# A change to a kernel

A Trainium2 kernel in Tile for eight cores. Each change is traced through the code before it is run; then its result is given, and at the end why.

## The reference

~~~python
import numpy as np
import jax
import jax.numpy as jnp
def _softmax(x, axis=-1):
    return jax.nn.softmax(x, axis=axis)
def _gelu(x):
    return jax.nn.gelu(x, approximate=True)
def _silu(x):
    return jax.nn.silu(x)
def _sigmoid(x):
    return jax.nn.sigmoid(x)
def _layernorm(x, axis=-1, eps=1e-5):
    m = jnp.mean(x, axis=axis, keepdims=True)
    v = jnp.var(x, axis=axis, keepdims=True)
    return (x - m) / jnp.sqrt(v + eps)
def _scatter_add(tgt, idx, src, axis=0):
    return tgt.at[idx].add(src)
def _segment_sum(src, seg, n):
    return jax.ops.segment_sum(src, seg, n)
kernel_name = 'mk_rec_standalone_d1_rec_572006'
def setup_float32(seed: int = 0):
    np.random.seed(seed)
    _w = jnp.asarray
    def _rec_inputs():
        import jax
        import jax.numpy as jnp
        _rk = jax.random.key(0)
        r_x = -0.000520686 + 1.00062 * jax.random.normal(jax.random.fold_in(_rk, 1), (1024, 512), jnp.float32)
        return r_x
    r_x = _rec_inputs()
    def _L0_rec_setup():
        import jax, jax.numpy as jnp
        import numpy as np
        FEATURE_SIZE = 512
        MODEL_SIZE = 512
        EMBEDDING_SIZE = 64
        BATCH = 4096
        key = jax.random.key(0)
        k_x, k_w, k_lw, k_lb = jax.random.split(key, 4)
        x = jax.random.normal(k_x, (BATCH, FEATURE_SIZE), dtype=jnp.float32)
        weight = jax.random.uniform(k_w, (EMBEDDING_SIZE, FEATURE_SIZE, MODEL_SIZE), dtype=jnp.float32)
        bound = 1.0 / np.sqrt(FEATURE_SIZE)
        lin_w = jax.random.uniform(k_lw, (MODEL_SIZE, FEATURE_SIZE), dtype=jnp.float32, minval=-bound, maxval=bound)
        lin_b = jax.random.uniform(k_lb, (MODEL_SIZE,), dtype=jnp.float32, minval=-bound, maxval=bound)
        return {'x': x, 'weight': weight, 'lin_w': lin_w, 'lin_b': lin_b}
    _L0_rec_all = _L0_rec_setup()
    _L0_rec_in = {k: v for k, v in _L0_rec_all.items() if k in ('weight', 'lin_w', 'lin_b', )}
    del _L0_rec_all
    return {
        "r_x": r_x,
        "L0_rec_weight": _L0_rec_in["weight"],
        "L0_rec_lin_w": _L0_rec_in["lin_w"],
        "L0_rec_lin_b": _L0_rec_in["lin_b"],
    }
def reference_float32(r_x, L0_rec_weight, L0_rec_lin_w, L0_rec_lin_b):
    import jax
    import jax.numpy as jnp
    def _L0_rec_ref(x, weight, lin_w, lin_b):
        import jax, jax.numpy as jnp
        import numpy as np
        FEATURE_SIZE = 512
        MODEL_SIZE = 512
        EMBEDDING_SIZE = 64
        BATCH = 4096
        out_lin = x @ lin_w.T + lin_b
        xv = jnp.einsum('bf,efm->bem', x, weight)
        zp = jnp.einsum('bf,efm->bem', jnp.square(x), jnp.square(weight))
        interaction = 0.5 * jnp.sum(jnp.square(xv) - zp, axis=1)
        return out_lin + interaction
    y = _L0_rec_ref(r_x, L0_rec_weight, L0_rec_lin_w, L0_rec_lin_b)
    return y
def setup_inputs():
    return {k: jnp.asarray(v).astype(jnp.bfloat16) for k, v in setup_float32(0).items()}
def reference(**inputs):
    out = reference_float32(**{k: v.astype(jnp.float32) for k, v in inputs.items()})
    return jax.tree.map(lambda v: v.astype(jnp.bfloat16), out)
~~~

## The kernel

This version passes the check below.

~~~python
from concourse import mybir
from concourse.masks import make_identity
BF = mybir.dt.bfloat16
F32 = mybir.dt.float32
ALU = mybir.AluOpType
ACTF = mybir.ActivationFunctionType
ENG = mybir.EngineType
M = 64
E = 64
NB = 8
EC = 8
NC = E // EC
WP = ((4, 5), (6, 7), (2, 3))
W_READY = (13200, 15100, 17100, 18700, 20300, 21900, 23500, 25100)
def input_shard_spec():
    ax = ("core_a", "core_b", "hbm")
    return {
        "L0_rec_weight": (None, None, ax),
        "L0_rec_lin_w": (ax, None),
        "L0_rec_lin_b": (ax,),
    }
def kernel(tc, ins, outs):
    nc = tc.nc
    x, w, lw, lb = (ins[k] for k in ("r_x", "L0_rec_weight", "L0_rec_lin_w", "L0_rec_lin_b"))
    out = outs[0]
    with (
        tc.sbuf_pool(name="const", bufs=1) as cp,
        tc.sbuf_pool(name="work", bufs=3) as wp,
        tc.sbuf_pool(name="squares", bufs=10) as gp,
        tc.sbuf_pool(name="mid", bufs=6) as mp,
        tc.sbuf_pool(name="w2", bufs=5) as qp,
        tc.psum_pool(name="ps", bufs=7) as pp,
        tc.psum_pool(name="ps1", bufs=1) as pp1,
    ):
        ident = cp.tile([128, 128], BF, name="ident")
        half = cp.tile([128, 128], BF, name="half")
        zt = cp.tile([128, 256], BF, name="zt")
        xb = [cp.tile([128, 512], BF, name=f"xb{t}") for t in range(NB)]
        wt = [cp.tile([128, EC, 4, M], BF, name=f"wt{k}") for k in range(NC)]
        tw = [[cp.tile([128, EC, 2, M], BF, name=f"tw{g}_{i}") for i in range(4)] for g in range(len(WP))]
        lwn = cp.tile([M, 512], BF, name="lwn")
        bias = cp.tile([128, M], BF, name="bias")
        xT = [cp.tile([128, 4, 128], BF, name=f"xT{t}") for t in range(NB)]
        x2T = [cp.tile([128, 4, 128], BF, name=f"x2T{t}") for t in range(NB)]
        sx = [[cp.tile([128, 2, 128], BF, name=f"sx{i}_{j}") for j in range(4)] for i in range(NB // 2)]
        lwT = cp.tile([128, 4, M], BF, name="lwT")
        s2 = cp.tile([128, 4, M], BF, name="s2")
        wacc = cp.tile([128, 4 * M], F32, name="wacc")
        xp = [cp.tile([128, 4, 128], BF, name=f"xp{t}") for t in range(NB // 2)]
        accb = cp.tile([128, 4, M], BF, name="accb")
        r2 = cp.tile([128, NB, M], F32, name="r2")
        res = cp.tile([128, NB, M], BF, name="res")
        every = cp.tile([128, NB, 8, M], BF, name="every")
        lz = pp1.tile([128, NB, M], F32, name="lz")
        tiny = cp.tile([128, 1], F32, name="tiny")
        V = nc.vector
        xv = x.rearrange("(t p) f -> t p f", p=128)
        def load_w(k, a, b):
            nc.sync.dma_start(
                out=wt[k][:, a:b].rearrange("p e c m -> p e (c m)"),
                in_=w[k * EC + a:k * EC + b].rearrange("e (p c) m -> p e (c m)", c=4),
            )
        def load_x(t):
            nc.sync.dma_start(out=xb[t][:], in_=xv[t])
        V.memset(zt[:], 0.0)
        V.memset(wacc[:], 0.0)
        def loads():
            load_x(0)
            load_w(0, 0, 2)
            load_w(0, 2, 4)
            load_x(1)
            load_w(0, 4, 8)
            load_x(2)
            load_w(1, 0, EC)
            load_x(3)
            for k in range(2, NC):
                load_w(k, 0, EC)
                if k == 3:
                    nc.sync.dma_start(out=lwn[:], in_=lw[:, :])
                    nc.sync.dma_start(out=bias[:], in_=lb[None, :].to_broadcast([128, M]))
            for t in range(4, NB):
                load_x(t)
        make_identity(nc, ident[:])
        nc.gpsimd.tensor_scalar_mul(half[:], ident[:], 0.5)
        clk = {"pe": 11800.0, "dve": 11800.0, "act": 11800.0, "pool": 12300.0, "dma": 27300.0}
        chains = []
        later = []
        STEAL = 400.0
        room = [450.0]
        LAT = 200.0
        DEP = 127.0
        class Chain:
            def __init__(self, ops, ready, gate, prio):
                self.ops, self.ready, self.gate, self.prio = list(ops), ready, gate, prio
            def one(self):
                eng, cost, fn, *more = self.ops.pop(0)
                start = max(clk[eng], self.ready)
                fn()
                clk[eng] = start + cost
                gap = more[0]() if more else DEP if self.ops and self.ops[0][0] == eng else LAT
                self.ready = clk[eng] + gap
                if not self.ops and self in chains:
                    chains.remove(self)
        def push(ops, ready=None, gate=None, prio=5):
            ch = Chain(ops, clk["pe"] if ready is None else ready, gate, prio)
            chains.append(ch)
            return ch
        def force(ch):
            while ch.ops:
                ch.one()
        def now(eng, run, cost, ready, fn):
            run(ready)
            fn()
            clk[eng] = max(clk[eng], ready) + cost
            return clk[eng]
        def dve_now(cost, ready, fn):
            return now("dve", lambda u: run_chains("dve", u - 150), cost, ready, fn)
        def act_now(cost, ready, fn):
            return now("act", run_act, cost, ready, fn)
        def run_chains(eng, until):
            while True:
                ok = [c for c in chains if c.ops[0][0] == eng and (c.gate is None or c.gate())]
                hit = [c for c in ok if c.ready <= clk[eng]]
                if hit:
                    ch = min(hit, key=lambda c: c.prio)
                elif ok:
                    ch = min(ok, key=lambda c: c.ready)
                if not ok or max(clk[eng], ch.ready) >= until:
                    if until > 1e8 or not spare(eng, until):
                        return
                    continue
                ch.one()
        def spare(eng, until):
            if eng == "pool":
                return until > clk[eng] and (w_half(eng) or xsq_one(eng))
            it = min(later, key=lambda c: c[0]) if later else None
            if it and max(clk["dve"], it[0]) < until - 300 and clk["act"] > max(clk["dve"], it[0]) + STEAL:
                later.remove(it)
                clk["dve"] = max(clk["dve"], it[0]) + 335
                it[1]("dve", clk["dve"])
                return True
            if x2c and max(clk["dve"], x2c[0][1]) < until - 335:
                return xsq_one("dve")
            return False
        def run_act(until):
            while True:
                it = min(later, key=lambda c: c[0]) if later else None
                start = max(clk["act"], it[0]) if it else until
                if start < until:
                    later.remove(it)
                    clk["act"] = start + 520
                    it[1]("act", clk["act"])
                elif not (until - clk["act"] > room[0] and until < 1e8 and w_half("act")):
                    return
        def tick(dt):
            clk["pe"] += dt
            run_act(clk["pe"])
            run_chains("dve", clk["pe"])
            run_chains("pool", clk["pe"])
        def drain():
            while later or chains:
                n = len(later) + sum(len(c.ops) for c in chains)
                run_act(1e9)
                run_chains("dve", 1e9)
                run_chains("pool", 1e9)
                assert n > len(later) + sum(len(c.ops) for c in chains)
        def dma_add(out_ap, in_ap, ns=728):
            def result():
                clk["dma"] = max(clk["dma"], clk["pool"] + 300) + ns
                return clk["dma"] + 1000 - clk["pool"]
            return ("pool", 540, lambda: nc.gpsimd.dma_start(out=out_ap, in_=in_ap, accum_op=ALU.add), result)
        def transpose_x(t):
            ps = pp.tile([128, 512], F32, name="mm")
            pt = ps[:].bitcast(BF)[:, 0:512].rearrange("p (c b) -> p c b", c=4)
            for c in range(4):
                nc.tensor.transpose(pt[:, c], xb[t][:].rearrange("b (p c) -> b c p", c=4)[:, c, :], ident[:])
            if t == 0:
                V.tensor_copy(xT[t][:, 0:2], pt[:, 0:2])
                V.tensor_copy(xT[t][:, 2:4], pt[:, 2:4])
            else:
                dve_now(331, clk["pe"] + LAT, lambda: V.tensor_copy(xT[t][:], pt))
            xsq(t, 12300 if t < 2 else clk["pe"] + 1000)
        def xsq(t, ready):
            x2c.append([t, ready])
        x2c = []
        def xsq_one(eng, always=False):
            start = max(clk[eng], clk["pe"] - 600)
            if not x2c or (start < x2c[0][1] and not always):
                return False
            t, ready = x2c.pop(0)
            (nc.gpsimd if eng == "pool" else V).tensor_mul(x2T[t][:], xT[t][:], xT[t][:])
            clk[eng] = max(start, ready) + (1107 if eng == "pool" else 335)
            return True
        def transpose_x_by_dma(t):
            def f():
                nc.gpsimd.tensor_copy(xp[t - 4][:], xb[t][:].rearrange("b (p c) -> b c p", c=4))
                nc.sync.dma_start_transpose(out=xT[t][:], in_=xp[t - 4][:].rearrange("b c p -> b (c p)"))
            return ("pool", 571, f, lambda: 2600)
        pend = {t: [] for t in range(NB)}
        first = {}
        done = [0] * NB
        def mms(t, k, dst, a=0, b=EC):
            for c in range(4):
                nc.tensor.matmul(dst, xT[t][:, c, :], wt[k][:, a:b, c, :], start=c == 0, stop=c == 3)
        class Group:
            def __init__(self):
                self.tile = gp.tile([128, 4, EC, M], BF, name="g")
                self.given = self.filled = 0
        def slot(t):
            if not pend[t] or pend[t][-1].given == 4:
                pend[t].append(Group())
            g = pend[t][-1]
            g.given += 1
            return g, g.tile[:, g.given - 1]
        def mark(t):
            done[t] += 1
        seen = {NB - 2: [], NB - 1: []}
        added = {NB - 2: 0, NB - 1: 0}
        def last_tiles(t, ap, ready):
            got = seen[t]
            got.append(ap)
            n = len(got)
            acc = got[0]
            def add(src):
                V.tensor_add(acc, acc, src)
                added[t] += 1
            if t == NB - 2 and n > 1:
                push([("dve", 335, lambda: add(ap))], ready + LAT, lambda: added[t] == n - 2, 2)
            elif n == 2:
                push([("dve", 335, lambda: add(ap))], ready + LAT)
            elif n in (4, 6):
                a = got[n - 2]
                push([
                    ("pool", 1107, lambda: nc.gpsimd.tensor_add(a, a, ap)),
                    ("dve", 335, lambda: add(a)),
                ], ready + LAT, None, 1)
                if n == 6:
                    push(
                        [("dve", 202, lambda: (V.tensor_add(accb[:], acc[:, 0:4], acc[:, 4:8]), mark(t)))],
                        None, lambda: added[t] == 3, 1,
                    )
        def squared(t, place, ready):
            group, ap = place
            if t >= NB - 2:
                last_tiles(t, ap, ready)
                return
            group.filled += 1
            if group.filled < 4:
                return
            g = group.tile
            halve = dma_add(g[:, 0:2], g[:, 2:4])
            if t not in first:
                first[t] = g, push([halve], ready + LAT)
            else:
                g1, ch = first[t]
                s = [None]
                def both():
                    s[0] = mp.tile([128, EC, M], BF, name="s")
                    V.tensor_add(s[0][:], g1[:, 0], g1[:, 1])
                fold = [halve, dma_add(g1[:, 0:2], g[:, 0:2])]
                if t in (4, 5):
                    fold = [
                        ("dve", 602, lambda: V.tensor_add(g[:, 0:2], g[:, 0:2], g[:, 2:4])),
                        ("dve", 602, lambda: V.tensor_add(g1[:, 0:2], g1[:, 0:2], g[:, 0:2])),
                    ]
                push(
                    [*fold, ("dve", 335, both)] + final_ops(t, s),
                    max(ready + LAT, ch.ready), lambda: not ch.ops, 4,
                )
        def square(t, src, ready):
            sq = slot(t)
            end = act_now(478, ready, lambda: nc.scalar.activation(sq[1], src, ACTF.Square))
            squared(t, sq, end)
        def std(t, k):
            ps = pp.tile([128, EC, M], F32, name="mm")
            mms(t, k, ps[:])
            square(t, ps[:], clk["pe"] + 1052 + LAT)
        def sums_x(i, eng):
            a1, a2 = xT[2 * i], xT[2 * i + 1]
            S1, S2, S3, S4 = sx[i]
            return [
                (eng[0], eng[1], lambda: eng[2].tensor_add(S1[:], a2[:, 0:2], a2[:, 2:4])),
                (eng[0], eng[1], lambda: eng[2].tensor_sub(S3[:], a1[:, 0:2], a2[:, 0:2])),
                (eng[0], eng[1], lambda: eng[2].tensor_sub(S2[:], S1[:], a1[:, 0:2])),
                (eng[0], eng[1], lambda: eng[2].tensor_sub(S4[:], a1[:, 2:4], S2[:])),
            ]
        DV = ("dve", 202, nc.vector)
        PL = ("pool", 623, nc.gpsimd)
        def sums_w(g):
            ka, kb = WP[g]
            T1, T2, T3, T4 = tw[g]
            b1, b2 = wt[ka], wt[kb]
            return [
                ("dve", 602, lambda: V.tensor_sub(T1[:], b2[:, :, 0:2], b1[:, :, 0:2])),
                ("dve", 602, lambda: V.tensor_sub(T3[:], b2[:, :, 2:4], b2[:, :, 0:2])),
                ("dve", 602, lambda: V.tensor_sub(T2[:], b2[:, :, 2:4], T1[:])),
                ("dve", 602, lambda: V.tensor_sub(T4[:], b1[:, :, 2:4], T2[:])),
            ]
        xs, ws = {}, {}
        def block(pairs, on_step, fill=None, early=False):
            st = [{} for _ in pairs]
            def need(g, n_s, n_t):
                i, w = pairs[g]
                for ch, left in ((xs[i], 4 - n_s), (ws[w], 4 - n_t)):
                    while len(ch.ops) > left:
                        ch.one()
                        clk["pe"] = max(clk["pe"], ch.ready)
            T1, T2 = [2 * i for i, _ in pairs], [2 * i + 1 for i, _ in pairs]
            S = [sx[i] for i, _ in pairs]
            T = [tw[w] for _, w in pairs]
            B1, B2 = ([wt[WP[w][j]] for _, w in pairs] for j in range(2))
            def bank(g, nm):
                st[g][nm] = pp.tile([128, EC, M], F32, name="mm")
            def prod(g, nm, lhs, lc, rhs, rc, first):
                ps = st[g][nm]
                for c in range(2):
                    nc.tensor.matmul(
                        ps[:], lhs[:, lc + c, :], rhs[:, :, rc + c, :], start=first and c == 0, stop=c == 1,
                        skip_group_check=True,
                    )
            def snap(g, bk, nm):
                st[g][nm] = mp.tile([128, EC, M], F32, name="snap")
                st[g][nm + "t"] = act_now(
                    478, clk["pe"] + 526 + LAT, lambda: nc.scalar.copy(st[g][nm][:], st[g][bk][:])
                )
            def combine(g, bk, nm, t):
                c = mp.tile([128, EC, M], BF, name="cm")
                end = dve_now(
                    602, max(st[g][nm + "t"], clk["pe"]) + LAT,
                    lambda: V.tensor_add(c[:], st[g][bk][:], st[g][nm][:]),
                )
                sq = slot(t)
                def sq_of(eng, e):
                    if eng == "act":
                        nc.scalar.activation(sq[1], c[:], ACTF.Square)
                    else:
                        V.tensor_mul(sq[1], c[:], c[:])
                    squared(t, sq, e)
                later.append([end + LAT, sq_of])
            late = []
            def step():
                tick(526)
                for f in late:
                    f()
                late.clear()
                on_step()
            def p1(g):
                bank(g, "A")
                prod(g, "A", xT[T1[g]], 0, B1[g], 0, True)
                snap(g, "A", "a")
                step()
            def p7(g):
                bank(g, "B")
                need(g, 2, 2)
                prod(g, "B", S[g][2], 0, T[g][2], 0, True)
                step()
            def p6(g):
                need(g, 3, 3)
                prod(g, "A", S[g][1], 0, T[g][1], 0, False)
                snap(g, "A", "b")
                step()
            def p2(g):
                bank(g, "C")
                prod(g, "C", xT[T1[g]], 2, B1[g], 2, True)
                step()
            def p5(g):
                need(g, 1, 1)
                prod(g, "A", S[g][0], 0, T[g][0], 0, False)
                snap(g, "A", "u")
                step()
            def p3(g):
                need(g, 4, 0)
                prod(g, "A", S[g][3], 0, B2[g], 2, False)
                square(T1[g], st[g]["A"][:], clk["pe"] + 526 + LAT)
                step()
            def p4(g):
                need(g, 0, 4)
                prod(g, "B", xT[T2[g]], 2, T[g][3], 0, False)
                late.append(lambda: combine(g, "B", "b", T2[g]))
                step()
            def c11(g):
                late.append(lambda: combine(g, "C", "a", T1[g]))
            def c22(g):
                late.append(lambda: combine(g, "B", "u", T2[g]))
            def plain(n):
                std(*fill[n])
                tick(1052)
            if fill:
                p1(0), plain(0), p6(0), p7(0), c11(0), p2(0), p5(0), plain(1), c22(0), p3(0), plain(2), p4(0)
                return
            p1(0), p1(1), p7(0), p7(1), p6(0), p6(1), p2(0)
            if early:
                c11(0), p5(0), p2(1)
                c22(0), p5(1)
                c11(1), p3(0)
                c22(1), p4(0), p3(1), p4(1)
                return
            c11(0), p5(0), p5(1)
            c22(0), p2(1)
            c22(1), p3(0)
            c11(1), p3(1)
            p4(0), p4(1)
        halves_left = [(k, j) for k in range(NC) for j in range(2)]
        wq = {}
        w_done = [0]
        w_sum = []
        w_chains = []
        w_prio = [8]
        w_free = [1e9] * NC
        WQ = 5
        def w_over(k):
            w_done[0] += 1
            w_free[k] = clk["dve"] + 1000
        def w_half(eng):
            if not halves_left:
                return False
            k, j = halves_left[0]
            start = max(clk[eng], clk["pe"] - 600)
            if start < max(W_READY[k], w_free[k - WQ] if k >= WQ else 0):
                return False
            clk[eng] = start
            halves_left.pop(0)
            if j == 0:
                wq[k] = qp.tile([128, EC, 4 * M], BF, name="wq"), []
            q, ends = wq[k]
            wk = wt[k][:].rearrange("p e c m -> p e (c m)")[:, 4 * j:4 * j + 4]
            if eng == "act":
                nc.scalar.activation(q[:, 4 * j:4 * j + 4], wk, ACTF.Square)
                clk[eng] += 947
            else:
                nc.gpsimd.tensor_mul(q[:, 4 * j:4 * j + 4], wk, wk)
                clk[eng] += 2073
            ends.append(clk[eng])
            if j == 1:
                h2 = wp.tile([128, 2, 4 * M], BF, name="wh2")
                h3 = wp.tile([128, 4 * M], BF, name="wh3")
                halve = ("dve", 602, lambda: V.tensor_add(q[:, 0:4], q[:, 0:4], q[:, 4:8]))
                w_chains.append(push([
                    halve if k < 4 else dma_add(q[:, 0:4], q[:, 4:8]),
                    ("dve", 335, lambda: (V.tensor_add(h2[:], q[:, 0:2], q[:, 2:4]), w_over(k))),
                    ("dve", 202, lambda: V.tensor_add(h3[:], h2[:, 0], h2[:, 1])),
                    ("dve", 335, lambda: (V.tensor_add(wacc[:], wacc[:], h3[:]), w_sum.append(k))),
                ], max(ends) + LAT, None, w_prio[0]))
            return True
        def final_ops(t, s):
            r = {}
            def halves():
                r["h"] = wp.tile([128, 4, M], BF, name="h")
                V.tensor_add(r["h"][:], s[0][:, 0:4], s[0][:, 4:8])
            def red():
                r["r"] = wp.tile([128, M], F32, name="r")
                V.tensor_reduce(
                    r["r"][:], r["h"][:].rearrange("p e m -> p m e"), axis=mybir.AxisListType.X, op=ALU.add
                )
            def scale():
                V.scalar_tensor_tensor(
                    out=r2[:, t], in0=r["r"][:], scalar=0.5, in1=bias[:], op0=ALU.mult, op1=ALU.add
                )
                done[t] = 3
            return [("dve", 202, halves), ("dve", 335, red), ("dve", 135, scale)]
        ov = out.rearrange("(t p) n -> p t n", p=128)
        def send(cc, sem, a, b):
            ev = every[:, a:b]
            cc.remote_dma_broadcast_einops(ev, res[:, a:b], remote_sem=sem, repeat="R p t f -> S p t R f")
            cc.wait_inc(sem, 16, acquire=[ev])
            nc.sync.dma_start(out=ov[:, a:b, :], in_=ev.rearrange("p t r m -> p t (r m)"))
        def finish(cc, sem, a, b):
            V.tensor_add(res[:, a:b], r2[:, a:b], lz[:, a:b])
            send(cc, sem, a, b)
        with tc.manual_schedule(engines={ENG.PE, ENG.Activation, ENG.DVE, ENG.Pool, ENG.SP}):
            loads()
            nc.scalar.activation(tiny[:], zt[:, 0:1], ACTF.Square)
            def warm(n):
                for _ in range(n):
                    nc.tensor.matmul(
                        lz[:].rearrange("p t m -> p (t m)")[:, 0:256], zt[:, 0:128], zt[:], start=True, stop=True
                    )
            warm(9)
            transpose_x(0)
            ps = pp.tile([128, EC, M], F32, name="mm")
            warm(2)
            mms(0, 0, ps[:, 0:2], 0, 2)
            mms(0, 0, ps[:, 2:4], 2, 4)
            transpose_x(1)
            mms(0, 0, ps[:, 4:8], 4, 8)
            clk["pe"] = 13700.0
            square(0, ps[:], clk["pe"] + LAT)
            transpose_x(2)
            std(1, 0)
            tick(1150)
            std(2, 0)
            tick(900)
            transpose_x(3)
            std(0, 1)
            tick(1100)
            std(3, 0)
            tick(1000)
            def stds(i, ks):
                for k in ks:
                    for t in (2 * i, 2 * i + 1):
                        std(t, k)
                        tick(1052)
            def lin_transpose():
                psl = pp.tile([128, 512], F32, name="mm")
                pl = psl[:].bitcast(BF)[:, 0:4 * M].rearrange("p (c m) -> p c m", c=4)
                for c in range(4):
                    nc.tensor.transpose(
                        pl[:, c], lwn[:].rearrange("m (p c) -> m c p", c=4)[:, c, :], ident[0:M, 0:M]
                    )
                dve_now(198, clk["pe"] + LAT, lambda: V.tensor_copy(lwT[:], pl))
            ws[2] = push(sums_w(2), 18800, None, 1)
            xs[0] = push(sums_x(0, PL), 14500, None, 1)
            xs[1] = push(sums_x(1, PL), None, None, 1)
            ws[0] = push(sums_w(0), 22000, None, 3)
            ws[1] = push(sums_w(1), 28000, None, 4)
            for t in (1, 2, 3):
                std(t, 1)
                tick(1052)
            lin_transpose()
            xch = [push([transpose_x_by_dma(t)], 26700 + 100 * t, None, 1) for t in range(4, NB)]
            def nothing():
                pass
            def plain_block(i):
                room[0] = 900.0
                block([(i, 0), (i, 1)], nothing)
                room[0] = 450.0
            def cross(w):
                room[0] = 900.0
                block([(0, w), (1, w)], nothing)
                room[0] = 450.0
            cross(2)
            cross(0)
            w_prio[0] = 2
            for ch in w_chains:
                ch.prio = 2
            for ch in xch:
                force(ch)
            for t in range(4, NB):
                xsq(t, clk["pe"])
            xs[2] = push(sums_x(2, DV), clk["pe"] + 1000, None, 4)
            xs[3] = push(sums_x(3, DV), clk["pe"] + 2000, None, 4)
            cross(1)
            std(4, 0)
            tick(1052)
            room[0] = 900.0
            block([(2, 2), (3, 2)], nothing)
            room[0] = 450.0
            with tc.collective(replica_groups=[list(range(8))], shared_outs=[every[:]], sems=4) as cc:
                plain_block(2)
                assert not halves_left
                wsc = push([
                    ("dve", 202, lambda: V.tensor_scalar_mul(s2[:].rearrange("p c m -> p (c m)"), wacc[:], -0.5)),
                ], None, lambda: len(w_sum) == NC, 0)
                i, t1, t2 = 3, 6, 7
                for t, k in ((5, 0), (4, 1), (5, 1)):
                    std(t, k)
                    tick(1052)
                if True:
                    count = [0]
                    steps = [0]
                    def skinny():
                        u = count[0]
                        count[0] += 1
                        if u >= NB:
                            return
                        clk["pe"] += 264
                        for c in range(4):
                            nc.tensor.matmul(lz[:, u], xT[u][:, c, :], lwT[:, c, :], start=c == 0, stop=False)
                        for c in range(4):
                            nc.tensor.matmul(lz[:, u], x2T[u][:, c, :], s2[:, c, :], start=False, stop=c == 3)
                    def send_part(sem, a, b):
                        assert all(d == 3 for d in done[a:b]), done
                        finish(cc, cc.sems[sem], a, b)
                    def on_step():
                        steps[0] += 1
                        if 4 < steps[0] < 9:
                            return
                        skinny()
                        if count[0] == 5:
                            push([("dve", 290, lambda: send_part(0, 0, 4))], clk["pe"] + 300, lambda: min(done[0:4]) == 3)
                        if count[0] == 8:
                            push([("dve", 203, lambda: send_part(1, 4, 6))], clk["pe"] + 300, lambda: min(done[4:6]) == 3 and len(seen[NB - 1]) > 4)
                    for ch in [*w_chains, wsc]:
                        force(ch)
                    while x2c:
                        xsq_one("pool", True)
                    block([(i, 0), (i, 1)], on_step, None, True)
                    for t, k in ((t1, 0), (t1, 1)):
                        std(t, k)
                        tick(1052)
                    fin_b = pp.tile([128, 512], F32, name="mm")
                    fin = [fin_b[:, M * j:M * j + M] for j in range(2)]
                    pre = wp.tile([128, 2, M], F32, name="pre")
                    push([("dve", 203, lambda: V.tensor_add(
                        pre[:], lz[:, t1:NB], bias[:].unsqueeze(1).to_broadcast([128, 2, M])
                    ))])
                    h6 = wp.tile([128, 4, M], BF, name="h")
                    push(
                        [("dve", 202, lambda: V.tensor_add(h6[:], seen[t1][0][:, 0:4], seen[t1][0][:, 4:8]))],
                        clk["pe"] + 1300, lambda: added[t1] == 7, 1,
                    )
                    def fin_sum(j, parts):
                        for n, p in enumerate(parts):
                            nc.tensor.matmul(fin[j], half[:], p, start=n == 0, stop=n == len(parts) - 1)
                    sq = [wp.tile([128, EC, M], BF, name="sq") for _ in range(2)]
                    ps = pp.tile([128, EC, M], F32, name="mm")
                    mms(t2, 0, ps[:])
                    act_now(478, clk["pe"] + 1052 + LAT, lambda: nc.scalar.activation(sq[0][:], ps[:], ACTF.Square))
                    tick(1052)
                    drain()
                    for a in (0, 4):
                        ps = pp.tile([128, EC, M], F32, name="mm")
                        mms(t2, 1, ps[:, a:a + 4], a, a + 4)
                        nc.scalar.activation(sq[1][:, a:a + 4], ps[:, a:a + 4], ACTF.Square)
                    fin_sum(0, [h6[:, e] for e in range(4)])
                    V.tensor_add(res[:, t1], pre[:, 0], fin[0])
                    send(cc, cc.sems[2], t1, t2)
                    parts = [accb[:, e] for e in range(4)] + [sq[0][:, e] for e in range(8)]
                    parts += [sq[1][:, e] for e in range(8)]
                    fin_sum(1, parts)
                    V.tensor_add(res[:, t2], pre[:, 1], fin[1])
                    send(cc, cc.sems[3], t2, NB)
~~~

## The check

Each version is built for the chip and then run in the instruction-level simulator with its race detector on. The run must end, and the outputs must be finite and agree with the reference within bounds. A version can fail by a data race, a semaphore race, a deadlock, NaN or inf, wrong values, a read of memory that it has not written, or a refusal by the build. The simulator fills memory that was never written with NaN and refuses most reads of bytes that still belong to an earlier tile. Tile gives a tile its slot at its first write; tiles of one tag take their slots in the order in which the code first writes them, while other ready work may be reordered; a deadlock over slots is found when the kernel is built.

## Change 1, to the kernel above

~~~diff
--- before.py
+++ after.py
@@ -558,50 +558,48 @@
                 if True:
                     count = [0]
                     steps = [0]
+                    fin = {}
                     def skinny():
                         u = count[0]
                         count[0] += 1
-                        if u >= NB:
-                            return
+                        dst = fin[u][:, 0:M] if u in fin else lz[:, u]
                         clk["pe"] += 264
                         for c in range(4):
-                            nc.tensor.matmul(lz[:, u], xT[u][:, c, :], lwT[:, c, :], start=c == 0, stop=False)
+                            nc.tensor.matmul(dst, xT[u][:, c, :], lwT[:, c, :], start=c == 0, stop=False)
                         for c in range(4):
-                            nc.tensor.matmul(lz[:, u], x2T[u][:, c, :], s2[:, c, :], start=False, stop=c == 3)
+                            nc.tensor.matmul(
+                                dst, x2T[u][:, c, :], s2[:, c, :], start=False, stop=c == 3 and u not in fin
+                            )
                     def send_part(sem, a, b):
                         assert all(d == 3 for d in done[a:b]), done
                         finish(cc, cc.sems[sem], a, b)
                     def on_step():
                         steps[0] += 1
-                        if 4 < steps[0] < 9:
-                            return
-                        skinny()
-                        if count[0] == 5:
+                        if steps[0] < 5 or steps[0] > 10 and count[0] < 6:
+                            skinny()
+                        if steps[0] == 6:
                             push([("dve", 290, lambda: send_part(0, 0, 4))], clk["pe"] + 300, lambda: min(done[0:4]) == 3)
-                        if count[0] == 8:
+                        if steps[0] == 14:
                             push([("dve", 203, lambda: send_part(1, 4, 6))], clk["pe"] + 300, lambda: min(done[4:6]) == 3 and len(seen[NB - 1]) > 4)
                     for ch in [*w_chains, wsc]:
                         force(ch)
                     while x2c:
                         xsq_one("pool", True)
                     block([(i, 0), (i, 1)], on_step, None, True)
-                    for t, k in ((t1, 0), (t1, 1)):
-                        std(t, k)
+                    for t in (t1, t2):
+                        fin[t] = pp.tile([128, 512], F32, name="mm")
+                    for k in (0, 1):
+                        std(t1, k)
+                        skinny()
                         tick(1052)
-                    fin_b = pp.tile([128, 512], F32, name="mm")
-                    fin = [fin_b[:, M * j:M * j + M] for j in range(2)]
-                    pre = wp.tile([128, 2, M], F32, name="pre")
-                    push([("dve", 203, lambda: V.tensor_add(
-                        pre[:], lz[:, t1:NB], bias[:].unsqueeze(1).to_broadcast([128, 2, M])
-                    ))])
                     h6 = wp.tile([128, 4, M], BF, name="h")
                     push(
                         [("dve", 202, lambda: V.tensor_add(h6[:], seen[t1][0][:, 0:4], seen[t1][0][:, 4:8]))],
                         clk["pe"] + 1300, lambda: added[t1] == 7, 1,
                     )
-                    def fin_sum(j, parts):
+                    def fin_sum(t, parts):
                         for n, p in enumerate(parts):
-                            nc.tensor.matmul(fin[j], half[:], p, start=n == 0, stop=n == len(parts) - 1)
+                            nc.tensor.matmul(fin[t][:, 0:M], half[:], p, start=False, stop=n == len(parts) - 1)
                     sq = [wp.tile([128, EC, M], BF, name="sq") for _ in range(2)]
                     ps = pp.tile([128, EC, M], F32, name="mm")
                     mms(t2, 0, ps[:])
@@ -612,11 +610,11 @@
                         ps = pp.tile([128, EC, M], F32, name="mm")
                         mms(t2, 1, ps[:, a:a + 4], a, a + 4)
                         nc.scalar.activation(sq[1][:, a:a + 4], ps[:, a:a + 4], ACTF.Square)
-                    fin_sum(0, [h6[:, e] for e in range(4)])
-                    V.tensor_add(res[:, t1], pre[:, 0], fin[0])
+                    fin_sum(t1, [h6[:, e] for e in range(4)])
+                    V.tensor_add(res[:, t1], fin[t1][:, 0:M], bias[:])
                     send(cc, cc.sems[2], t1, t2)
                     parts = [accb[:, e] for e in range(4)] + [sq[0][:, e] for e in range(8)]
                     parts += [sq[1][:, e] for e in range(8)]
-                    fin_sum(1, parts)
-                    V.tensor_add(res[:, t2], pre[:, 1], fin[1])
+                    fin_sum(t2, parts)
+                    V.tensor_add(res[:, t2], fin[t2][:, 0:M], bias[:])
                     send(cc, cc.sems[3], t2, NB)
~~~

### Trace

1. The hunks, in order.
- `fin = {}` is new; `skinny` picks `dst` (64 fp32 columns) in `lz` or in `fin[u]`; the `u >= NB` return goes; the last `stop` depends on `u not in fin`.
- `on_step` moves the skinny groups and pushes the sends at steps 6 and 14.
- After the block, two full-bank "mm" tiles become `fin[6]` and `fin[7]`; `skinny` runs after each `std(t1, k)`; `fin_b`, `pre` and its chain go.
- `fin_sum` uses `start=False`; the two closing adds read `fin[t]` and `bias`.

2. Step count of the block with `early=True`: p1, p1, p7, p7, p6, p6, p2 are steps 1 to 7; then p5(0) 8, p2(1) 9, p5(1) 10, p3(0) 11, p4(0) 12, p3(1) 13, p4(1) 14. The condition reads `steps < 5 or (steps > 10 and count < 6)`. Steps 1 to 4 issue u = 0..3. Steps 5 to 10 issue none. Step 11 issues u = 4 and step 12 issues u = 5. At 13 and 14 count is 6, so none. The loop after the block issues u = 6 at k = 0 and u = 7 at k = 1. The total is eight, so the removed guard would never have fired, and the `fin` keys 6 and 7 exist by then.

3. Is a send able to read `lz` before it is written? Step 6 comes after u = 0..3 and its chain reads `lz[:, 0:4]`. Step 14 comes after u = 4, 5 and reads `lz[:, 4:6]`. Both steps exist, so both pushes happen. The r2 side is held by the gates `min(done[0:4]) == 3` and `min(done[4:6]) == 3`, which the assert repeats. The second gate also wants `len(seen[NB - 1]) > 4`: tile 7 gets two squares from block `(3, 2)` and four from the last block, six in all, so `drain()` can open it. Columns 6 and 7 of `lz` are now unwritten, but their only reader was `pre`, which is removed.

4. Accumulation in `lz`. It is `[128, 8, 64]` fp32, 2 KiB, one bank. Each `start=True` clears the written bits of the whole bank. The Trainium skill's PSUM page says this clears bits, not data, and harms only a group still open there. For u = 0..5, `u not in fin` is true, so `stop=c == 3` closes each eight-matmul group before the next starts. Earlier sums stay as data. Nothing adds to them later.

5. Accumulation in `fin[6]`: the first matmul has `start=True`, seven follow with `start=False` and no stop, since `u in fin`. Between them and `fin_sum` run std(6,1), the skinny group of u = 7 and the tile-7 matmuls. Does any of these clear its bits? Each writes another tile's bank: `fin[7]` and the `ps` tiles are `[128, 512]` fp32 or the same size, a full bank each, so no live tile shares one. `fin_sum(t1, ...)` then adds four matmuls with `start=False` onto set bits, and `fin_sum(t2, ...)` twenty, the last with stop. Both write the same columns 0:64 and the same 128 partitions, so the group is well formed.

6. Arithmetic. Before: `pre = lz + bias`, plus half of the sum of squares. Now the bank holds x·lwT plus x²·s2 (s2 carries -0.5) plus `half[:]` times the parts, and `bias[:]` is added at the end. The `bias` tile is `[128, 64]`, matching `fin[t][:, 0:M]` and `res[:, t]`. The sum is the same, all in fp32 until `res`.

7. Legality of the new add: one PSUM input, one SBUF bf16 input, output in SBUF. The Trainium skill's PSUM page allows at most one PSUM tensor input to a VectorE instruction, and this has one. `skinny`'s operands are bf16 in SBUF, and `lwT` and `s2` are 64 columns wide.

8. Slots of "mm": seven, with `lz` the eighth bank. First writes after the block go std(6,0), fin6, std(6,1), fin7, tile 7 k=0, then two half tiles: seven tiles. Could a fin tile held to the end starve them? Even round the ring these seven take seven different slots, and those they replace come from the block. The block's readers are all emitted inside it: snaps and p3's square at once, and combines through `late`, which the same or the next `step()` flushes; p4(1) is flushed at step 14. Every reader precedes the new writer in code order, so no cycle forms. That the `tile()` calls for fin come before std's is harmless, as slots are given at first write.

9. PE and DVE on the `lz` bank: the send of 0:4 may now be emitted between step 6 and u = 4 at step 11. The DVE read and the PE write are on one tile's bank, which Tile orders in program order. The read depends on u = 0..3, emitted earlier, and u = 4 waits for the read. Neither points forward. With `fin` split over two banks, the read of fin[6] does not meet the matmuls of fin[7].

10. The clock model shifts: steps 9 and 10 lose 264 ns each, and the first send comes earlier. Do the deferred queues overrun a pool under the fixed order? "cm" has six buffers and this block makes exactly six, none after it. A seventh outstanding tile would need an older square still unemitted at step 14; `run_act` takes the lowest ready time first, and everything up to step 5 is unchanged. "snap" also makes six, each consumed by a combine. "squares" has ten: sixteen groups exist in all, and the last two, tile 6's and tile 7's second groups, start late in this block. Six earlier groups must be released by then, and tiles 0 to 3 alone hold eight whose squares ended before `plain_block(2)`. The exact emission times cannot be tabulated by hand, so a small doubt stays.

11. Sends. The order 0, 1, 2, 3 is the same program on every core, each with its own semaphore and its own range of `every`. An earlier first send needs only its own res rows. The body of `wait_inc` and the engine that issues the remote DMA are not printed. The range `res[:, 0:4]` is written once, and rows 6 and 7 are still written just before their sends.

12. Names: `fin` is bound once and mutated, so the closures see it; `pre`, `fin_b` have no remaining use. `h6` keeps its chain and its gate `added[t1] == 7`: tile 6 gets 2 + 4 + 2 = 8 squares, so seven adds. `drain()` emits it before `fin_sum(t1, ...)`.

13. Weighing. The riskiest new access is the group left open in `fin[t]` across other matmuls. It is closed by `fin[t] = pp.tile([128, 512], F32, name="mm")`, a bank to itself, and by `start=c == 0` in `skinny`. The remaining doubt is a slot cycle from shifted emission order, for which no line gives a concrete path. The forecast is a pass.

Verdict before the run: it passes the check (chance of passing: 88 in 100).

### Result

The version passed the check.

## Why change 1 passed

A near version gave wrong values:

~~~text
AssertionError: relative error 8.263237e-01 > 2e-2
assert 0.8263236751523213 < 0.02
~~~

From that version to this one:

~~~diff
--- before.py
+++ after.py
@@ -576,7 +576,6 @@
                     def on_step():
                         steps[0] += 1
-                        if 4 < steps[0] < 11 or count[0] >= 6:
-                            return
-                        skinny()
+                        if steps[0] < 5 or steps[0] > 10 and count[0] < 6:
+                            skinny()
                         if steps[0] == 6:
                             push([("dve", 290, lambda: send_part(0, 0, 4))], clk["pe"] + 300, lambda: min(done[0:4]) == 3)
~~~

The easiest place to break was the pair of pushes in `on_step`, which hold the only writes of output tiles 0 to 5. The new line `if steps[0] < 5 or steps[0] > 10 and count[0] < 6:` guards `skinny()` alone, so every call goes on to the tests `steps[0] == 6` and `steps[0] == 14`.

The near version put the complementary condition before a `return`. At step 6, `4 < steps[0] < 11` holds, so `send_part(0, 0, 4)` is never pushed. Steps 11 and 12 raise `count[0]` to 6, so step 14 returns too and `send_part(1, 4, 6)` is never pushed. The asserts in `send_part` are skipped with it, and `drain()` checks only chains that exist.

Tiles 6 and 7 are sent by the separate `send` calls, so six of eight tiles stay unwritten. No count is announced on those two semaphores; the end-of-kernel wait covers only announced counts, so the run ends. Six equal tiles read as zero would give an error near 0.866; the message's 0.826 is of that size. What the unwritten output held is not printed, so the exact figure is only likely explained.

The rule is the code's own control flow.

On a chip. No chip run of this version is shown, and a pass in the simulator leaves that open.

The trace in hindsight. The forecast was right. Step 3 decided it: it showed that steps 6 and 14 exist and that both pushes are reached, though it did not quote the `return` whose removal makes that so. Step 2 counts fourteen steps, and the eight `skinny` groups recount correctly: four, two and two. Step 5 rightly gives each open `fin` group its own bank; its four and twenty parts recount.

Step 8 is false in one detail: the block first writes six "mm" tiles (A, B and C for each of two pairs), so of the seven tiles that the later ones replace round the ring, one is the tile of `std(5, 1)`, from before the block. Its only reader, the square in `std`, is emitted at once, so the conclusion stands. Step 10 left emission times untabulated and rested partly on a guess about released groups; the pass settles that door for the build and simulator. Step 11 rested on the unprinted `wait_inc`, which declares a count and orders later accesses to `ev`.

To carry over. When a callback triggers sends by step number, run every trigger step through any early return above it, and check that each output range is still sent; a send that is never pushed can leave the run finishing normally with wrong values.
